# A change to a kernel

A Trainium2 kernel in raw Bass. Each change is traced through the code before it is run; then its result is given, and at the end why.

## The inputs

The reference program's inputs, by name, type and shape:

~~~text
x: float32 [6250, 128]
src: int32 [106250]
dst: int32 [106250]
edge_attr_64: float32 [106250, 64]
edge_weight: float32 [106250]
L0_gnn_We1: float32 [64, 128]
L0_gnn_be1: float32 [128]
L0_gnn_We2: float32 [128, 128]
L0_gnn_be2: float32 [128]
L0_gnn_Wt: float32 [1, 128]
L0_gnn_bt: float32 [128]
L0_gnn_Wn1: float32 [256, 128]
L0_gnn_bn1: float32 [128]
L0_gnn_Wn2: float32 [128, 128]
L0_gnn_bn2: float32 [128]
~~~

## The kernel

This version passes the check below. Parts that the changes do not touch are left out, as marked.

~~~python
from contextlib import ExitStack
import concourse.bass as bass
from concourse import mybir
ALU = mybir.AluOpType
ACT = mybir.ActivationFunctionType
AX_X = mybir.AxisListType.X
F32 = mybir.dt.float32
BF16 = mybir.dt.bfloat16
I32 = mybir.dt.int32
DVE_ENGINE = mybir.EngineType.DVE
PE_ENGINE = mybir.EngineType.PE
ACT_ENGINE = mybir.EngineType.Activation
SP_ENGINE = mybir.EngineType.SP
P = 128
TILES = 4
GE = TILES * P
SG = 4
SE = SG * GE
W = 64
EPS = 1e-5
NEWTON = 3
NEWTON_START = 0x5f375a86
RSTD_STEPS = 3 + 3 * NEWTON
ROOT_BY = 8.0 / 3.0
BT = 4
XCH = 2
RING = 4
PAIR = 2
PE2 = PAIR * GE
EF_LAG, MSG_LAG, H_LAG, SUM_LAG, ADD_LAG, SUPER_LAG = 1, 2, 3, 3, 4, 6
RAW, RAW_BEFORE = 8, 4
ORDER = [0, 2, 1, 3]
# ... lines 33 to 44 stand in the diff
    SUPERS = 1 + E // SE
    G = SUPERS * SG
    SHARED = SUPERS * SE - E
    PAIRS = G // PAIR
    BODY = 4
    SLOTS = PAIR * BODY
    TURNS = SUPERS // 2
    FIRST_TURN = -(-(SPARE.stop + MSG_LAG) // BODY)
    SPAN_TABLES = 4
    SUFFIX_STEPS = next(n for n in range(16) if 1 << n >= SUPERS)
    STEPS = PAIRS + SUPER_LAG - 1
    ROWS = [P, G - P]
    BN = BT * P
    FULL = N // BN
    LAST = N - FULL * BN
    BLOCKS = [(P, BT)] * FULL + [(LAST, 1)]
    CHUNKS = FULL // XCH
    JOBS = BLOCKS + [(P, BT)] * RAW_BEFORE
    ZERO = -(-(N + W) // len(BLOCKS))
    assert C == P and F == 64 and E % SE and SUPERS % 2 == 0 and P < G <= 2 * P
    assert FULL % XCH == 0 and 0 < LAST <= P and 0 < SHARED <= GE
    assert TILES * C == BT * C and BT * C == BN and RAW == 2 * SG == SLOTS and RAW_BEFORE == SG
    table = nc.dram_tensor("node_table", (N, C), F32).ap()
    spans_dram = nc.dram_tensor("spans_dram", (G, 2), I32).ap()
    with ExitStack() as ctx:
        def sb(name, shape, dt=F32):
            return ctx.enter_context(nc.sbuf_tensor(name, shape, dt))
        def psum(name, shape):
            return ctx.enter_context(nc.psum_tensor(name, shape, F32))
        def sem(name):
            return ctx.enter_context(nc.semaphore(name))
        ident = sb("ident", [P, P])
        window_ids = sb("window_ids", [P, W])
        split_ids = sb("split_ids", [P, W1 // IDS, IDS + 1])
        we1 = sb("we1", [P, C])
        we2 = sb("we2", [P, C])
        wn1 = sb("wn1", [P, 2, C])
        wn2 = sb("wn2", [P, C])
        be1_c, be2_c, wt_c, bt_c = (sb(n, [P, 1]) for n in ("be1_c", "be2_c", "wt_c", "bt_c"))
        bn1_all = sb("bn1_all", [P, C])
        bn2_all = sb("bn2_all", [P, C])
        x_sb = sb("x_sb", [P, len(BLOCKS), BT * C])
        staged_own = sb("staged_own", [P, 3, BT * C])
        raw_own = sb("raw_own", [P, RAW - RAW_BEFORE, GE])
        acc = sb("acc", [P, 2, N + W])
        sums, counts = acc[:, 0, :], acc[:, 1, :]
        zero_c = sb("zero_c", [P, 1])
        eps_c, eps_root = sb("eps_c", [P, 1]), sb("eps_root", [P, 1])
        src_rows = sb("src_rows", [P, 2, GE], I32)
        dst_rows = sb("dst_rows", [P, 2, GE], I32)
        span_f = sb("span_f", [P, 2, 2])
        span_i = sb("span_i", [P, 2, 2], I32)
        src_e = sb("src_e", [P, G, TILES], I32)
        raw_e = sb("raw_e", [P, RAW, TILES], I32)
        dst_e = sb("dst_e", [P, G, TILES])
        dst_more = sb("dst_more", [P, TILES])
        spans = sb("spans", [1, G, 2], I32)
        widths = sb("widths", [1, G])
        widest = sb("widest", [1, SUPERS], I32)
        widest_all = sb("widest_all", [1, 1], I32)
        least_from = sb("least_from", [1, 2, 2 * SUPERS])
        lowest = sb("lowest", [1, SUPERS], I32)
        ea = [sb(f"ea{i}", [P, SG, TILES * F]) for i in range(2)]
        ew = [sb(f"ew{i}", [P, SG, GE]) for i in range(2)]
        eaT = sb("eaT", [P, 2, PAIR * 2 * P])
        h1 = sb("h1", [P, 2, PE2])
        tw = sb("tw", [P, 2, PE2])
        efw = sb("efw", [P, 2, PE2])
        gathered = sb("gathered", [P, SLOTS, GE])
        act_fetched = dst_rows[:, 0, 0:2 * C].bitcast(F32).rearrange("p (a c) -> p a c", c=C)
        fetched = sb("fetched", [P, 2, C])
        h = sb("h", [P, SLOTS, GE])
        onehot = sb("onehot", [P, 2, PAIR * TILES, W1])
        onehot_more = sb("onehot_more", [P, TILES, W])
        found = sb("found", [P, BODY, PAIR, 2, W])
        hits_more = sb("hits_more", [P, W])
        ids_f = h[:, 0:4, :].rearrange("p (a b) e -> p a b e", a=2)
        table_sb = ([h1[:, b // 2, b % 2 * GE:(b % 2 + 1) * GE] for b in range(RING)] + [tw[:, 0, 0:GE]]
# ... lines 123 to 130 left out
        psT = psum("psT", [P, PAIR * 2 * P])
# ... lines 132 to 139 left out
        xT_banks = [psT[:, :], psS[:, :]]
        table_banks = [psE[:, 0, :], psE[:, 1, :], psM[:, 0, :], psM[:, 1, :]]
        end_banks = [psT[:, 0:C], psE[:, 1, 0:C], psH[:, 0, 0:C], psH[:, 1, 0:C]]
# ... lines 143 to 171 left out
        eaT_ps, eaT_ready, h1_ps, h1_ready, tw_ready = (
            sem(n) for n in ("eaT_ps", "eaT_ready", "h1_ps", "h1_ready", "tw_ready"))
# ... lines 174 to 211 left out
        def wait(eng, semaphore, value):
            if not (isinstance(value, int) and value <= 0):
                eng.wait_ge(semaphore, value)
        def wait_table(eng):
            for r, n in enumerate((RING, RING, len(BLOCKS) - 2 * RING)):
                eng.wait_ge(table_out[r], 16 * n)
        def live(i, k, lag):
            return not isinstance(i, int) or 0 <= i * BODY + k - lag < PAIRS
        def upto(n):
            return min(n, PAIRS) if isinstance(n, int) else n
        def super_at(i, k):
            return i * 2 + (k - SUPER_LAG) // 2
        def super_live(i, k):
            return k % 2 == 0 and (not isinstance(i, int) or 0 <= super_at(i, k) < SUPERS)
# ... lines 226 to 290 left out
        def numbers_of(engine, p, parts):
            g = p * PAIR + PAIR - 1
            return nc.values_load_multi_w_load_instructions(
                src_rows[g % P:g % P + 1, g // P, :].rearrange("a (j p) -> a j p", j=TILES)
                [:, ORDER[TILES - 1], parts.start:parts.stop], engines=(engine,), min_val=0, max_val=N - 1,
# ... lines 296 to 304 left out
            n = p if p < SPARE.start else p - len(SPARE)
            return gather_in[n % BODY][part], n // BODY * (16 * PART[part])
        def added_for(p):
            if p >= CLOSE_FROM:
                return p - 1
            if p in SPARE:
                return RAW_BEFORE // PAIR + p - SPARE.start + 1
            return max(p - (BODY - 1) - (len(SPARE) if p < SPARE.stop + BODY else 0), 0)
        def by_group(a):
            return [a[E - SE:E].rearrange("(g e) -> g e", e=GE),
                    a[0:(P - SG) * GE].rearrange("(g e) -> g e", e=GE),
                    a[(P - SG) * GE:(G - SG) * GE].rearrange("(g e) -> g e", e=GE)]
        col, row = "(c a) -> c a", "(a c) -> a c"
        loads_first = [(wn1[:, :, :], Wn1.rearrange("(a k) c -> k a c", k=P)),
                       (bn1_all[:, :], bn1.rearrange(row, a=1).to_broadcast([P, C]))]
        loads_act = [(we1[0:F, :], We1), (we1[F:2 * F, :], We1), (be1_c[:, :], be1.rearrange(col, a=1)),
                     (we2[:, :], We2)]
        loads_sp = [(bt_c[:, :], bt.rearrange(col, a=1)), (wt_c[:, :], Wt.rearrange("a c -> c a")),
                    (be2_c[:, :], be2.rearrange(col, a=1))]
        loads_late = [(wn2[:, :], Wn2), (bn2_all[:, :], bn2.rearrange(row, a=1).to_broadcast([P, C]))]
        N_WEIGHTS = len(loads_act) + len(loads_sp)
        @block.sync
        def _(sp):
            def load_x(c):
                sp.dma_start(x_sb[:, c * XCH:(c + 1) * XCH, :],
                             x_blocks[:, c * XCH:(c + 1) * XCH, :]).then_inc(x_in[c], 16)
            def load_rows(tile, a, landed):
                last, first, second = by_group(a)
                for to, of in ((tile[0:SG, 0, :], last), (tile[SG:P, 0, :], first), (tile[0:ROWS[1], 1, :], second)):
                    sp.dma_start(to, of).then_inc(landed, 16)
            def edges_of(n):
                return (E - SE if n < 2 else (n // 2 - 1) * SE) + n % 2 * PE2
            def load_edges(n):
                of = edge_attr[bass.ds(edges_of(n), PE2), :]
                to = ea[n // 2 % 2][:, n % 2 * PAIR:(n % 2 + 1) * PAIR, :]
                if n < RAW // PAIR:
                    sp.dma_start(to, of.rearrange("(g p j) f -> p g (j f)", p=P, j=TILES)).then_inc(ea_in[n % BODY], 16)
                else:
                    sp.dma_start(to.rearrange("p g (j f) -> p (g j) f", j=TILES),
                                 of.rearrange("(t p) f -> p t f", p=P)).then_inc(ea_in[n % BODY], 16)
            def load_weights_of(n):
                sp.dma_start(ew[n // 2 % 2][:, n % 2 * PAIR:(n % 2 + 1) * PAIR, :].rearrange("p g e -> p (g e)"),
                             edge_weight[bass.ds(edges_of(n), PE2)].rearrange("(a e) -> a e", a=1).to_broadcast([P, PE2]))\
                    .then_inc(ew_in[n % BODY], 16)
            def load_raw_e(n, a, b):
                part = src[E - SE:E] if a < SG else src[0:SE]
                sp.dma_start(raw_e[:, a:b, :], part.rearrange("(g p j) -> p g j", p=P, j=TILES)
                             [:, a % SG:(b - 1) % SG + 1, :]).then_inc(raw_e_in[n], 16)
            load_raw_e(0, 0, 2)
            for c in range(CHUNKS):
                load_x(c)
                if c == 1:
                    load_raw_e(1, 2, 4)
                if c == 3:
                    load_raw_e(2, 4, 8)
                    load_rows(src_rows, src, src_in)
            sp.dma_start(x_sb[0:LAST, FULL, 0:C], x_last).then_inc(x_in[CHUNKS], 16)
            load_rows(dst_rows, dst, dst_in)
            for to, of in loads_sp:
                sp.dma_start(to, of).then_inc(weights_in, 16)
            for b, (rows, n) in enumerate(BLOCKS):
                sp.wait_ge(table_ready, b + 1)
                sp.dma_start(table_blocks[:, b, :] if b < FULL else table_last,
                             table_sb[b][0:rows, 0:n * C]).then_inc(table_out[min(b // RING, 2)], 16)
                if b == RING:
                    load_edges(0)
                    load_edges(1)
            load_weights_of(0)
            load_weights_of(1)
            sp.wait_ge(span_ready, 2)
            for r in range(2):
                sp.dma_start(spans_dram[r * P:r * P + ROWS[r], :], span_i[0:ROWS[r], r, :]).then_inc(span_out, 16)
            load_edges(2)
            load_edges(3)
            sp.wait_ge(span_out, 32)
            sp.dma_start(spans[:, :, :], spans_dram.rearrange("(a g) k -> a g k", a=1)).then_inc(spans_in, 16)
            for to, of in loads_late:
                sp.dma_start(to, of).then_inc(late_in, 16)
# ... lines 383 to 396 stand in the diff
                        .then_inc(rows_in[f % 2], 16)
            for n in range(BODY, PAIRS):
                sp.wait_ge(eaT_ps, n - BODY + 1)
                load_edges(n)
                if n == BODY:
                    sp.wait_ge(src_in, 48)
                fetch_rows(n)
                sp.wait_ge(tw_ready, n - BODY + 1)
                load_weights_of(n)
            for n in range(PAIRS, FETCHED[-1] + 4):
                fetch_rows(n)
            sp.wait_ge(last.y_done, 1)
            sp.dma_start(out_last, x_sb[0:LAST, FULL, 0:C]).then_inc(y_out, 16)
        @block.gpsimd
        def _(pool):
            pool.memset(ident[:, :], 0.0).then_inc(ident_ready, 1)
            pool.wait_ge(ident_ready, 1)
            pool.affine_select(out=ident[:, :], in_=ident[:, :], compare_op=ALU.not_equal, fill=1.0,
                               base=0, pattern=[[-1, P]], channel_multiplier=1).then_inc(ident_ready, 1)
            pool.iota(window_ids[:, :], pattern=[[1, W]], base=0, channel_multiplier=0,
                      allow_small_or_imprecise_dtypes=True).then_inc(window_ids_ready, 1)
            pool.iota(split_ids[:, :, :], pattern=[[IDS, W1 // IDS], [1, IDS + 1]], base=0, channel_multiplier=0,
                      allow_small_or_imprecise_dtypes=True).then_inc(window_ids_ready, 1)
            pool.memset(eps_c[:, :], ROOT_BY * ROOT_BY * EPS).then_inc(zero_ready, 1)
            pool.memset(zero_c[:, :], 0.0).then_inc(zero_ready, 1)
            def gather_rows(to, rows, index, landed, by=16):
                pool.indirect_dma_start(to, None, rows, bass.IndirectOffsetOnAxis(index, 0)).then_inc(landed, by)
            for g in range(RAW):
                if g % 2 == 0 and g <= SG:
                    pool.wait_ge(raw_e_in[g // 2], 16)
                for t in range(TILES):
                    gather_rows(raw_rows[g][:, t * C:(t + 1) * C], x, raw_e[:, g, ORDER[t]:ORDER[t] + 1], raw_in[g])
            pool.wait_ge(src_e_ready, 2)
            wait_table(pool)
            for p in range(RAW // PAIR, PAIRS):
                if p >= RAW // PAIR + BODY:
                    pool.wait_ge(pre_ready, added_for(p))
                    pool.nop(nofuse=True)
                for q in range(PAIR):
                    for t in range(TILES):
                        if p in FETCHED + ACT_FETCHED and q * TILES + t == PAIR * TILES - 1:
                            continue
                        if p < PAIRS - 1:
                            landed = landing(p, 0 if q * TILES + t < PART[0] else 1)[0]
                        else:
                            landed = last_gather_in[0 if q == 0 else 1 + t]
                        gather_rows(rows_of(p)[:, q, t * C:(t + 1) * C], table,
                                    src_e[:, p * PAIR + q, t:t + 1], landed,
                                    32 if p in FETCHED + ACT_FETCHED and q * TILES + t == PAIR * TILES - 2 else 16)
        @block.scalar
        def _(act):
            for to, of in loads_first:
                act.dma_start(to, of).then_inc(wn1_in, 16)
            for to, of in loads_act:
                act.dma_start(to, of).then_inc(weights_in, 16)
            act.wait_ge(zero_ready, 2)
            nc.scalar.activation(shift[:, 0:1], zero_c[:, :], ACT.Sigmoid).then_inc(full.y_done, 1)
            def zero_counts(b):
                at = slice(b * ZERO, min(N + W, (b + 1) * ZERO))
                nc.scalar.activation(counts[:, at], zero_c[:, :].to_broadcast([P, at.stop - at.start]), ACT.Copy)\
                    .then_inc(tables_zero, 1)
            for b, (rows, n) in enumerate(JOBS):
                act.wait_ge(xT_ps, b + 1)
                wait(act, table_ps, b - (RING - 1))
                nc.scalar.activation(xT[:, b % RING, 0:n, 0:rows],
                                     xT_banks[b % 2].rearrange("p (t n) -> p t n", t=BT)[:, 0:n, 0:rows],
                                     ACT.Copy).then_inc(xT_ready, 1)
                if b < len(BLOCKS):
                    zero_counts(b)
            act.wait_ge(weights_in, 16 * N_WEIGHTS)
            blocks = count_blocks(act, "act_blocks")
            act_staged = count_blocks(act, "act_staged")
            def copy_sums(g, k):
                act.wait_ge(sum_ps, g + 1)
                nc.scalar.activation(found[:, k % BODY, :, 0, :], pair_sums, ACT.Copy).then_inc(sums_ready, 1)
            def place_rows(p):
                act.wait_ge(pre_ready, p - (BODY - 1))
                to = rows_of(p)[:, PAIR - 1, (TILES - 1) * C:TILES * C]
                if p in FETCHED:
                    f = FETCHED.index(p)
                    act.wait_ge(rows_in[f % 2], (f // 2 + 1) * (16 * P))
                    nc.scalar.activation(to, fetched[:, f % 2, :], ACT.Copy).then_inc(placed, 1)
                else:
                    f = ACT_FETCHED.index(p)
# ... lines 481 to 495 stand in the diff
                        .then_inc(act_rows_in[f % 2], 16)
            def relu(at):
                return nc.scalar.activation(at, at, ACT.Relu)
            def last_step(at):
                copy_sums(PAIRS - 2, PAIRS - 2)
                act.wait_ge(last_pre, 1)
                relu(h[:, at, :]).then_inc(last_h, 1)
                for t in range(TILES):
                    act.wait_ge(last_pre, 2 + t)
                    relu(h[:, at + 1, t * C:(t + 1) * C]).then_inc(last_h, 1)
            def copy_raw(n):
                act.wait_ge(raw_xT_ps, n + 1)
                nc.scalar.activation(raw_xT, raw_bank, ACT.Copy).then_inc(raw_xT_ready, 1)
            def step(i, k):
                s = i * BODY + k
                if s >= PAIRS + 2:
                    if s == PAIRS + 2:
                        last_step((PAIRS - 1) % BODY * PAIR)
                    return
                if live(i, k, ADD_LAG):
                    copy_sums(s - ADD_LAG, k - ADD_LAG)
                if TILE < k <= TILE + BT // 2 and 1 <= i < TURNS:
                    finish_one(act, blocks, low["now"], lambda b: copy_tiles((k - TILE - 1) * 2), False)
                if live(i, k, H_LAG):
                    g = s - H_LAG
                    at = g % BODY * PAIR
                    act.wait_ge(pre_ready, g + 1)
# ... lines 523 to 532 stand in the diff
                if s == 0:
                    act.wait_ge(table_out[0], 16 * RING)
                    relu_h1(s)
                if s == 1:
                    act.wait_ge(table_out[1], 16 * RING)
                if live(i, k, 0):
                    if s < BODY:
                        for n in ([], [0], [1], [2, 3])[s]:
                            weigh(n)
                    else:
                        weigh(s)
                        fetch_rows(s)
                    if 0 < s < BODY:
                        relu_h1(s)
                if s == RAW - RAW_BEFORE - 2:
                    copy_raw(s + 1)
            def weigh(s):
                act.wait_ge(ew_in[s % BODY], s // BODY * 16 + 16)
                wait(act, efw_ready, s - 1)
                of = ew[s // 2 % 2][:, s % 2 * PAIR:(s % 2 + 1) * PAIR, :]
                to = tw[:, s % 2, :]
                if s < RAW // PAIR:
                    to = to.rearrange("c (o q i p) -> c q o i p", o=2, q=PAIR, i=2)
                    of = of.rearrange("c q (p i o) -> c q o i p", i=2, o=2)
                    parts = [(to[:, q, :, :, :], of[:, q, :, :, :]) for q in range(PAIR)]
                else:
                    parts = [(to.rearrange("c (o m p) -> c o m p", o=2, p=P),
                              of.rearrange("c q (i o p) -> c o (q i) p", i=2, o=2))]
                for to, of in parts:
                    made = nc.scalar.activation(to, of, ACT.Sigmoid, bias=bt_c[:, :], scale=wt_c[:, :])
                made.then_inc(tw_ready, 1)
            def relu_h1(s):
                act.wait_ge(h1_ps, s + 1)
                nc.scalar.activation(h1[:, s % 2, :], psH[:, :, :].rearrange("p r e -> p (r e)"), ACT.Relu,
                                     bias=be1_c[:, :]).then_inc(h1_ready, 1)
            def copy_tiles(t):
                nc.scalar.activation(y_rows[:, t:t + 2, :].rearrange("p t c -> p (t c)"), y_ps, ACT.Copy)\
                    .then_inc(y_copied, 1)
            def make_rows(room, b, tiles):
                act.wait_ge(room.shift_ready, b + 1)
                act.nop(nofuse=True)
                for t in tiles:
                    nc.scalar.activation(room.x_at(b, t, 1).rearrange("p a c -> p (a c)"), room.y[:, t, :],
                                         ACT.Identity, bias=shift[:, t:t + 1], scale=rstd[:, t:t + 1])\
                        .then_inc(room.y_done, 1)
            def make_block(b):
                make_rows(full, b, range(BT))
                store_block(b)
            def store_block(b):
                act.wait_ge(full.y_done, b * BT + (BT + full.free))
                act.dma_start(out_blocks[:, bass.ds(b, 1), :], x_sb[:, bass.ds(b, 1), :]).then_inc(y_out, 16)
            def stage(b):
                for to, of in ((staged_counts, counts), (staged_sums, sums)):
                    nc.scalar.activation(to.rearrange("c (t p) -> c t p", t=BT),
                                         of[:, bass.ds(b * BN, BN)].rearrange("c (p t) -> c t p", t=BT), ACT.Copy)\
                        .then_inc(staged, 1)
            def stage_half(b):
                nc.scalar.activation(staged_sums.rearrange("c (t p) -> c t p", t=BT)[:, BT // 2:BT, :],
                                     sums[:, bass.ds(b * BN, BN)].rearrange("c (p t) -> c t p", t=BT)[:, BT // 2:BT, :],
                                     ACT.Copy).then_inc(end_staged, 1)
            def finish(i, k):
                if k == STAGE and 1 <= i <= TURNS:
                    low["before"] = low.get("now")
                if k == STAGE and 1 <= i < TURNS:
                    act.wait_ge(acc_added, (i * BODY - ADD_LAG + 1) * PAIR)
                    low["now"] = lowest_of(ACT_ENGINE, i)
                    finish_one(act, act_staged, low["now"], stage, True)
                if k == ROWS_AT and 2 <= i <= TURNS:
                    finish_one(act, blocks, low["before"], make_block, True)
            low = {}
            straight_line(act, step, finish)
            b = act.snap(blocks, min_val=0, max_val=FULL)
            with act.If(b < FULL):
                b = act.snap(blocks, min_val=0, max_val=FULL - 1)
                nc.scalar.activation(eps_root[:, :], eps_c[:, :], ACT.Sqrt)
                act.wait_ge(acc_added, G)
                stage_half(b)
                act.wait_ge(full.moments_ready, b * BT + BT)
# ... lines 611 to 620 left out
        def _(pe):
            def transpose_ids(a, b):
                rows = ids_f[0:ROWS[b], a, b, :].rearrange("g (j p) -> g j p", j=TILES)
                for q, j in enumerate(ORDER):
                    mm = nc.tensor.transpose(ids_banks[a][b][:, q * P:q * P + ROWS[b]], rows[:, j, :],
                                             ident[0:ROWS[b], 0:ROWS[b]])
                if a == 1 and b == 0:
                    rows = ids_f[0:RAW, a, b, :].rearrange("g (p j) -> g j p", j=TILES)
                    for q, j in enumerate(ORDER):
# ... lines 630 to 672 left out
            def more_windows(m, s, k, wide):
                with pe.If(wide >= W):
                    wait(pe, efw_ready, upto(s - EF_LAG))
                    if isinstance(m, int) and m == SUPERS - 1:
# ... lines 677 to 707 left out
            def step(i, k):
# ... lines 709 to 711 left out
                raw = isinstance(i, int) and i == 0
                if k == TILE and not (isinstance(i, int) and not 1 <= i < TURNS):
# ... lines 714 to 717 left out
                if live(i, k, 0):
                    wait(pe, eaT_ready, s)
                    pe.wait_ge(ea_in[k], i * 16 + 16)
                    for q in range(PAIR):
                        for a in range(2):
                            mm = nc.tensor.transpose(psT[:, (q * 2 + a) * P:(q * 2 + a + 1) * P],
                                                     ea[k // 2][:, k % 2 * PAIR + q, a * P:(a + 1) * P], ident[:, :])
                    mm.then_inc(eaT_ps, 1)
# ... lines 726 to 732 left out
                late_sums = isinstance(i, int) and s in (SUM_LAG, PAIRS + 1)
                if not late_sums:
                    sums_step(i, k, s)
                if live(i, k, MSG_LAG):
                    g = s - MSG_LAG
                    if isinstance(i, int) and g == PAIRS - 1:
                        pe.wait_ge(pre_ready, PAIRS - 1)
                    if raw and k == MSG_LAG:
                        pe.wait_ge(dst_e_ready, 2)
                    pe.wait_ge(efw_ready, g + 1)
                    for q in range(PAIR):
                        for t in range(TILES):
                            at = t // 2 * (PAIR * 2) + q * 2 + t % 2
                            of = slice(at * P, (at + 1) * P)
                            mm = nc.tensor.matmul(psM[:, q, t * P:(t + 1) * P], efw[:, (k - MSG_LAG) % 2, of],
# ... lines 748 to 753 left out
                if live(i, k, 0):
                    follow_gathers(s, 0)
                    pe.wait_ge(eaT_ready, s + 1)
# ... lines 757 to 760 left out
                    for a in range(2):
                        mm = nc.tensor.matmul(psH[:, a, :], we1[a * F:(a + 1) * F, :],
                                              eaT[a * F:(a + 1) * F, k % 2, :], start=True, stop=True)
                    mm.then_inc(h1_ps, 1)
                if raw and k in (0, 2):
                    raw_product(k)
                if live(i, k, EF_LAG):
# ... lines 768 to 780 left out
            def sums_step(i, k, s):
                if live(i, k, SUM_LAG) and not (isinstance(i, int) and s - SUM_LAG == PAIRS - 1):
                    pe.wait_ge(h_ready, s - SUM_LAG + 1)
                if TILE <= k < TILE + BT // 2 and not (isinstance(i, int) and not 1 <= i < TURNS):
                    finish_one(pe, blocks, low["now"], lambda b: node_tiles(b, (k - TILE) * 2), k > TILE)
                if live(i, k, SUM_LAG):
                    g = s - SUM_LAG
                    if isinstance(i, int) and g == PAIRS - 1:
# ... lines 789 to 814 left out
            def follow_gathers(s, part):
                p = s - MSG_LAG
                if isinstance(p, int) and RAW // PAIR <= p < PAIRS - 1:
                    landed, count = landing(p, part)
                    pe.wait_ge(landed, count)
# ... lines 820 to 864 left out
        def _(dve):
# ... lines 866 to 871 left out
            def find_spans(b):
                for n, op in enumerate((ALU.min, ALU.max)):
# ... lines 874 to 945 left out
            def find_hits(to, dst_at):
                tiles = to.shape[1]
                return nc.vector.tensor_tensor(
                    to, window_ids[:, :].rearrange("p (a w) -> p a w", a=1).to_broadcast([P, tiles, W]),
                    dst_at.rearrange("p (t a) -> p t a", a=1).to_broadcast([P, tiles, W]), ALU.is_equal)
# ... lines 951 to 958 left out
            def more_windows(m, s, wide):
                with dve.If(wide >= W):
                    dve.wait_ge(acc_added, upto(s - ADD_LAG) * PAIR)
                    if isinstance(s, int) and s > PAIRS + 1:
                        dve.wait_ge(last_counted, 2 * PAIR)
                    for q in range(SG):
                        lo, hi = span_of(DVE_ENGINE, m * SG + q)
                        with dve.If(hi - lo >= W):
                            dve.reg_add(wide_groups, wide_groups, 1)
                            nc.vector.tensor_scalar(dst_more[:, :], dst_of(m * SG + q), -float(W), None, ALU.add)\
                                .then_inc(more_first, 1)
                            dve.wait_ge(more_first, dve.snap(wide_groups, min_val=1))
                            dve.nop(nofuse=True)
                            with dve.Fori(lo + W, hi + 1, W) as at:
                                dve.reg_add(windows, windows, 1)
                                n = dve.snap(windows, min_val=1)
                                find_hits(onehot_more[:, :, :], dst_more[:, :]).then_inc(more_onehot, 1)
                                dve.wait_ge(more_onehot, n)
                                nc.vector.tensor_scalar(dst_more[:, :], dst_more[:, :], -float(W), None, ALU.add)\
                                    .then_inc(more_moved, 1)
                                add_tiles(hits_more[:, :], onehot_more[:, :, :]).then_inc(more_hits, 1)
                                dve.wait_ge(more_hits, n)
                                add_at(counts, at, hits_more[:, :]).then_inc(more_counted, 1)
                                dve.wait_ge(more_sum, n)
                                add_at(sums, at, psE[:, 0, 0:W]).then_inc(more_added, 1)
                                dve.wait_ge(more_moved, n)
                                dve.wait_ge(more_counted, n)
                                dve.wait_ge(more_added, n)
            ahead = {}
            def make_pre(to, of, rows):
                return nc.vector.tensor_tensor(to, of, rows, ALU.add)
            def hot(g, k, q):
                dst = dst_of(g * PAIR + q)
                for t in range(TILES):
                    made = nc.vector.tensor_scalar(
                        onehot[:, (k - MSG_LAG) % 2, q * TILES + t, :].rearrange("p (a b) -> p a b", b=IDS),
                        split_ids[:, :, 0:IDS], dst[:, t:t + 1], None, ALU.is_equal)
                made.then_inc(onehot_ready, 1)
            def hits(g, k):
                dve.wait_ge(onehot_ready, (g + 1) * PAIR)
                nc.vector.tensor_reduce(
                    found[:, (k - MSG_LAG) % BODY, :, 1, :],
                    onehot[:, (k - MSG_LAG) % 2, :, 0:W].rearrange("p (q t) w -> p q w t", q=PAIR), AX_X, ALU.add)\
                    .then_inc(hits_ready, 1)
            def second_layer(g, k):
                dve.wait_ge(ef_ps, g + 1)
                nc.vector.scalar_tensor_tensor(efw[:, (k - EF_LAG) % 2, :],
                                               psE[:, :, :].rearrange("p r e -> p (r e)"), be2_c[:, :],
                                               tw[:, (k - EF_LAG) % 2, :], ALU.add, ALU.mult)\
                    .then_inc(efw_ready, 1)
            def first_layer(g, k):
                dve.wait_ge(h1_ps, g + 1)
                nc.vector.tensor_scalar(h1[:, k % 2, :], psH[:, :, :].rearrange("p r e -> p (r e)"), be1_c[:, :], 0.0,
                                        ALU.add, ALU.max).then_inc(h1_ready, 1)
            def pre(g, i, k):
                place = (k - MSG_LAG) % BODY
                at = slice(place * PAIR, (place + 1) * PAIR)
                dve.wait_ge(msg_ps, g + 1)
                if isinstance(g, int) and g < RAW // PAIR:
                    rows = raw_pairs[g]
                    if g < RAW_BEFORE // PAIR:
                        dve.wait_ge(table_ready, len(BLOCKS) + (g + 1) * PAIR)
                    else:
                        dve.wait_ge(raw_ready, (g + 1) * PAIR - RAW_BEFORE)
                else:
                    slot = (place - len(SPARE)) % BODY * PAIR
                    rows = rows_of(g) if isinstance(g, int) else gathered[:, slot:slot + PAIR, :]
                    for part in range(2):
                        landed, count = (landing(g, part) if isinstance(g, int)
                                         else (gather_in[slot // PAIR][part], (i - 1) * (16 * PART[part])))
                        dve.wait_ge(landed, count)
                make_pre(h[:, at, :], psM[:, :, :], rows).then_inc(pre_ready, 1)
            def step(i, k):
                s = i * BODY + k
                if isinstance(i, int) and s == RAW - RAW_BEFORE - 1:
                    add_raw_bias(s)
                if checked[DVE_ENGINE] and super_live(i, k):
                    more_windows(super_at(i, k), s, widest_of(DVE_ENGINE, super_at(i, k)))
                    if isinstance(i, int) and super_at(i, k) == SUPERS - 1:
                        stage_first_counts()
# ... lines 1039 to 1044 stand in the diff
                    dve.wait_ge(sums_ready, g + 1)
                    wait(dve, acc_added, g * PAIR)
                    add_found(lows[0], (k - ADD_LAG) % BODY, 0).then_inc(acc_added, 1)
                if live(i, k, MSG_LAG):
                    g = s - MSG_LAG
                    if isinstance(g, int) and g == 0:
                        dve.wait_ge(dst_e_ready, 2)
                    hot(g, k, 0)
                if live(i, k, ADD_LAG):
                    g = s - ADD_LAG
                    dve.wait_ge(acc_added, g * PAIR + 1)
                    add_found(lows[1], (k - ADD_LAG) % BODY, 1).then_inc(acc_added, 1)
                if live(i, k, MSG_LAG):
                    hot(s - MSG_LAG, k, 1)
                    hits(s - MSG_LAG, k)
                if isinstance(i, int) and s == PAIRS:
                    dve.wait_ge(sum_ps, PAIRS - 2)
                    for q in range(PAIR):
                        hot(PAIRS - 1, k + 1, q)
                    hits(PAIRS - 1, k + 1)
                    for n in range(PAIRS - 3, PAIRS):
                        last_lows[n] = least_of(DVE_ENGINE, n * PAIR)
                    second_layer(PAIRS - 1, k)
                    pre(PAIRS - 2, i, k)
                    return
                if isinstance(i, int) and s == 0:
                    for r in range(2):
# ... lines 1072 to 1081 stand in the diff
                    if isinstance(i, int) and s < ADD_LAG:
                        dve.wait_ge(tw_ready, s - EF_LAG + 1)
                    second_layer(s - EF_LAG, k)
                if isinstance(i, int) and s == 1:
                    add_raw_bias(1)
                    find_lowest()
                if k < BODY - 1 and live(i, k + 1, ADD_LAG):
                    ahead[k + 1] = least_of(DVE_ENGINE, (s + 1 - ADD_LAG) * PAIR)
            last_lows = {}
            def last_step(s):
                at = (PAIRS - 1) % BODY * PAIR
                if s == PAIRS + 1:
                    g = s - ADD_LAG
                    dve.wait_ge(sums_ready, g + 1)
                    for q in range(PAIR):
                        dve.wait_ge(acc_added, g * PAIR + q)
                        add_found(last_lows[g][q], g % BODY, q).then_inc(acc_added, 1)
                    dve.wait_ge(hits_ready, PAIRS)
                    for n in range(2 * PAIR):
                        if n == 0:
                            dve.wait_ge(acc_added, (g + 1) * PAIR)
                        else:
                            dve.wait_ge(last_counted, n)
                        g, q = PAIRS - 2 + n // PAIR, n % PAIR
                        add_at(counts, last_lows[g][q], found[:, g % BODY, q, 1, :]).then_inc(last_counted, 1)
                    if not checked[DVE_ENGINE]:
                        stage_first_counts()
                    dve.wait_ge(msg_ps, PAIRS)
                    dve.wait_ge(last_gather_in[0], 16 * TILES)
                    make_pre(h[:, at, :], psM[:, 0, :], rows_of(PAIRS - 1)[:, 0, :]).then_inc(last_pre, 1)
                    for t in range(TILES // 2):
                        pre_tile(at + 1, t)
                if s == PAIRS + 2:
                    dve.wait_ge(sums_ready, PAIRS - 1)
                    for q in range(PAIR):
                        add_sums(PAIRS - 2, q, found[:, (PAIRS - 2) % BODY, q, 0, :])
                    for t in range(TILES // 2, TILES):
                        pre_tile(at + 1, t)
                if s == PAIRS + 3:
                    for q in range(PAIR):
                        dve.wait_ge(sum_ps, PAIRS + q)
                        add_sums(PAIRS - 1, q, last_sums[q])
            def add_sums(g, q, of):
                dve.wait_ge(acc_added, g * PAIR + q)
                add_at(sums, last_lows[g][q], of).then_inc(acc_added, 1)
            def pre_tile(at, t):
                of = slice(t * C, (t + 1) * C)
                dve.wait_ge(last_gather_in[1 + t], 16)
                make_pre(h[:, at, of], psM[:, 1, of], rows_of(PAIRS - 1)[:, 1, of]).then_inc(last_pre, 1)
            def add_raw_bias(n):
                dve.wait_ge(raw_ps, n + 1)
                add_bias(raw_rows[RAW_BEFORE + n], raw_bank).then_inc(raw_ready, 1)
            blocks = count_blocks(dve, "dve_blocks")
            def stage_one(b, to, of):
                nc.vector.tensor_copy(to.rearrange("c (t p) -> c t p", t=BT),
                                      of[:, bass.ds(b * BN, BN)].rearrange("c (p t) -> c t p", t=BT))\
                    .then_inc(staged, 1)
            def stage(b):
                stage_one(b, staged_counts, counts)
                stage_one(b, staged_sums, sums)
            def stage_first_counts():
                b = dve.snap(blocks, min_val=0, max_val=FULL)
                with dve.If(b < FULL):
                    dve.wait_ge(last_counted, 2 * PAIR)
                    dve.nop(nofuse=True)
                    stage_one(dve.snap(blocks, min_val=0, max_val=FULL - 1), staged_counts, counts)
            def make_y(room, b, n, product):
                nc.vector.scalar_tensor_tensor(room.y, room.x_at(b, 0, n), 2.0, product,
                                               ALU.mult, ALU.add).then_inc(room.y_ready, 1)
                dve.wait_ge(room.y_ready, b + 1)
                dve.nop(nofuse=True)
                for t in range(n):
                    nc.vector.bn_stats(room.stats[:, t, :], room.y[:, t, :]).then_inc(room.stats_ready, 1)
            def moments(room, b, n):
                dve.wait_ge(room.stats_ready, b * n + n)
                dve.nop(nofuse=True)
                for t in range(n):
                    nc.vector.bn_aggr(mean_var[0:room.rows, room.at, :][:, t, :], room.stats[:, t, :])\
# ... lines 1160 to 1216 left out
            def finish(i, k):
                if k == SCALE and not (isinstance(i, int) and not 2 <= i <= TURNS):
                    finish_one(dve, blocks, lowest_of(DVE_ENGINE, i - 1), block_scale, True)
                if k == STAGE and not (isinstance(i, int) and not 1 <= i < TURNS):
                    low["now"] = lowest_of(DVE_ENGINE, i)
                if k == Y and not (isinstance(i, int) and not 1 <= i < TURNS):
# ... lines 1223 to 1285 left out
def kernel(**inputs):
# ... lines 1287 to 1292 left out
    for name in _INS:
        a = _np.ascontiguousarray(inputs[name])
        arrays[f"in_{name}"] = a
        args.append(nc.dram_tensor(f"in_{name}", a.shape, _mybir.dt.from_np(a.dtype), kind="ExternalInput").ap())
    shape, dtype = _OUT
    args.append(nc.dram_tensor("out_y", shape, _mybir.dt.from_np(_np.dtype(dtype)), kind="ExternalOutput").ap())
# ... lines 1299 to 1301 left out
~~~

## The check

Each version is built for the chip and then run in the instruction-level simulator with its race detector on. The run must end, and the outputs must be finite and agree with the reference within bounds. A version can fail by a data race, a semaphore race, a deadlock, NaN or inf, wrong values, a read of memory that it has not written, or a refusal by the build. The simulator fills memory that was never written with NaN and refuses most reads of bytes that still belong to an earlier tile. The race detector takes semaphore waits and drains, with what follows from them, as order. Queue order serves between TensorE's matmuls and transposes, except in the row-tile case below; on another engine it does not order a compute instruction's write after an earlier compute instruction's read, whatever the distance. It also counts as data races, when nothing orders them, two engines on one PSUM bank and 32-partition quadrant, reads included; two matmuls from different row tiles of one tiling mode into one bank and quadrant; and two Pool instructions in which different Q7 cores both read or both write the same 16 partitions, the cores being counted from each operand's start partition. A wait on an engine's compute instruction covers its earlier compute instructions. Most reads of SBUF or PSUM bytes last written under another tensor's name are refused, padding included.

## Change 1, to the kernel above

~~~diff
--- before.py
+++ after.py
@@ -33,12 +33,23 @@
 SRC_AT = 7
 W1, IDS = W + 1, 13
 PART = (6, PAIR * TILES - 6)
-CLOSE_FROM = 20
+CLOSE_FROM = 40
 SPARE = range(8, 10)
-FETCH_ROWS, FETCH_STEPS = 16, 8
-FETCHED = list(range(14, 103, FETCH_STEPS))
-ACT_ROWS, ACT_STEPS, ACT_FROM = 12, 11, 6
-ACT_FETCHED = [p + (p in FETCHED) for p in range(ACT_FROM + ACT_STEPS, 102, ACT_STEPS)]
+def row_steps(first, tiles):
+    steps, ends = {}, []
+    for f, rows in enumerate(tiles):
+        for n, count in enumerate(rows):
+            at = sum(rows[:n])
+            steps[first + n] = (f, range(at, at + count))
+        first += len(rows)
+        ends.append(first)
+        assert sum(rows) == P
+    return steps, ends
+EVEN, DENSE = 8 * [16], 3 * [20, 16] + [20]
+FETCH_STEPS, FETCHED = row_steps(10, [EVEN] + 4 * [DENSE, DENSE, EVEN])
+FETCHED = [n + 4 - 8 for n in FETCHED]
+ACT_STEPS, ACT_FETCHED = row_steps(5, [16 * [8]] + 9 * [[16, 12, 16, 12, 16, 12, 16, 12, 16]])
+ACT_FETCHED = [p + (p in FETCHED) for p in ACT_FETCHED]
 def gnn_kernel(nc, x, src, dst, edge_attr, edge_weight, We1, be1, We2, be2, Wt, bt, Wn1, bn1, Wn2, bn2, out):
     N, C = x.shape
     E, F = edge_attr.shape
@@ -383,14 +394,13 @@
             load_weights_of(2)
             load_weights_of(3)
             def fetch_rows(n):
-                f, at = divmod(n - (FETCHED[0] - FETCH_STEPS + 4), FETCH_STEPS)
-                if not 0 <= f < len(FETCHED) or at * FETCH_ROWS >= P:
+                if n not in FETCH_STEPS:
                     return
-                if f == 0 and at == 0:
+                f, parts = FETCH_STEPS[n]
+                if f == 0 and parts.start == 0:
                     wait_table(sp)
-                if at == 0 and f > 1:
+                if parts.start == 0 and f > 1:
                     sp.wait_ge(placed, f - 1)
-                parts = range(at * FETCH_ROWS, min((at + 1) * FETCH_ROWS, P))
                 rows = numbers_of(SP_ENGINE, FETCHED[f], parts)
                 for part, row in zip(parts, rows):
                     sp.dma_start(fetched[part:part + 1, f % 2, :], table[bass.ds(row, 1), :])\
@@ -481,15 +491,14 @@
                     act.wait_ge(act_rows_in[f % 2], (f // 2 + 1) * (16 * P))
                     nc.scalar.activation(to, act_fetched[:, f % 2, :], ACT.Copy).then_inc(act_placed, 1)
             def fetch_rows(s):
-                f, at = divmod(s - ACT_FROM, ACT_STEPS)
-                if not 0 <= f < len(ACT_FETCHED) or at * ACT_ROWS >= P:
+                if s not in ACT_STEPS:
                     return
-                if f == 0 and at == 0:
+                f, parts = ACT_STEPS[s]
+                if f == 0 and parts.start == 0:
                     act.wait_ge(src_in, 48)
                     wait_table(act)
-                if at == 0 and f > 1:
+                if parts.start == 0 and f > 1:
                     act.wait_ge(act_placed, f - 1)
-                parts = range(at * ACT_ROWS, min((at + 1) * ACT_ROWS, P))
                 rows = numbers_of(ACT_ENGINE, ACT_FETCHED[f], parts)
                 for part, row in zip(parts, rows):
                     act.dma_start(act_fetched[part:part + 1, f % 2, :], table[bass.ds(row, 1), :])\
@@ -523,10 +532,8 @@
                     relu(h[:, at:at + PAIR, :].rearrange("p q e -> p (q e)")).then_inc(h_ready, 1)
                 if s - 1 in FETCHED + ACT_FETCHED:
                     place_rows(s - 1)
-                if live(i, k, 0):
+                if s < BODY:
                     act.wait_ge(eaT_ps, s + 1)
-                    if s > BODY:
-                        act.wait_ge(h1_ps, s - 1)
                     nc.scalar.activation(eaT[:, k % 2, :], psT[:, :], ACT.Copy).then_inc(eaT_ready, 1)
                 if s < RAW - RAW_BEFORE - 1:
                     copy_raw(s)
@@ -1039,6 +1046,9 @@
                 if isinstance(i, int) and s > PAIRS:
                     last_step(s)
                     return
+                if live(i, k, 0) and not (isinstance(i, int) and s < BODY):
+                    dve.wait_ge(eaT_ps, s + 1)
+                    nc.vector.tensor_copy(eaT[:, k % 2, :], psT[:, :]).then_inc(eaT_ready, 1)
                 if live(i, k, ADD_LAG):
                     g = s - ADD_LAG
                     lows = ahead.pop(k) if k in ahead else least_of(DVE_ENGINE, g * PAIR)
@@ -1072,10 +1082,10 @@
                         dve.wait_ge(dst_ps, 1 + r)
                         spread(dst_e, 1, r, dst_e_ready)
                     add_raw_bias(0)
+                if live(i, k, MSG_LAG):
+                    pre(s - MSG_LAG, i, k)
                 if live(i, k, 0) and not (isinstance(i, int) and s < BODY):
                     first_layer(s, k)
-                if live(i, k, MSG_LAG):
-                    pre(s - MSG_LAG, i, k)
                 if isinstance(i, int) and s == 2:
                     add_raw_bias(2)
                 if live(i, k, EF_LAG):
~~~

### Trace

1. The hunks in diff order.
 - `CLOSE_FROM` goes from 20 to 40. `row_steps` now builds `FETCH_STEPS`/`FETCHED` for SP and `ACT_STEPS`/`ACT_FETCHED` for ACT.
 - SP `fetch_rows` takes its partition ranges from the dictionary. It touches `fetched`, `rows_in` and `placed`.
 - ACT `fetch_rows` does the same with `act_fetched`, `act_rows_in` and `act_placed`.
 - ACT copies `psT` to `eaT` only for `s < BODY`. Its waits on `eaT_ps` and `h1_ps` go for later steps.
 - DVE gains `tensor_copy(eaT[:, k % 2, :], psT)` for s >= 4, incrementing `eaT_ready`.
 - DVE runs `pre` before `first_layer`.

2. `CLOSE_FROM`. For p = 20..39, `added_for(p)` is now p-3. Pair p reuses the four-pair ring slot of p-4, whose reader is `pre(p-4)`, giving `pre_ready` = p-3. For p = 20 the Pool queue waits for 17, and `pre(16)` is the 17th increment. The PE's `follow_gathers` acts only for an integer p. In the `Fori` branch, with `FIRST_TURN` = ceil(12/4) = 3, the first integer pairs end at 9, so there the changed range is waited on by DVE alone. The slot reuse is ordered.

3. DVE's `eaT` write after PE's read. Slot s%2 was read by the first-layer matmul of s-2. For s >= 5, DVE has passed `first_layer(s-1)`, whose `h1_ps >= s` covers it. For s = 4, DVE step 3 ran `second_layer(2)` with `ef_ps >= 3`. PE issues that product at step 3, after h1(3), so h1(2) is covered. PE rewrites `psT` only after `wait(pe, eaT_ready, s)`. The operands are fp32, PSUM to SBUF, which is legal on VectorE.

4. Can ACT's and DVE's increments of `eaT_ready` mix? ACT gives 1..4. DVE's fifth follows `eaT_ps >= 5`, and PE's step 4 transposes follow `eaT_ready >= 4`. Every ACT increment therefore comes before DVE's first one.

5. The removed ACT copy also carried order for `tw` and the placed rows. DVE waits on `tw_ready` only for s < 4. At step s, does `second_layer(s-1)` still see `weigh(s-1)`? PE's `sums_step` at step s waits `h_ready >= s-2`, which ACT increments in its step s, after `weigh(s-1)`. The ef product follows on PE, and DVE waits `ef_ps >= s`. The path survives.
 For placed rows, `place_rows(p)` runs at ACT step p+1. PE at step p+2 waits `h_ready >= p`, incremented at ACT step p+2, before msg(p). `pre(p)` waits `msg_ps >= p+1`. This path survives too.

6. Does `pre` ahead of `first_layer` form a cycle? `pre(s-2)` needs msg(s-2), which needs `efw_ready >= s-1` from DVE step s-1. PE's h1(s) needs `eaT_ready >= s+1`, given at the top of DVE step s. Both are behind DVE's position. PE's wide-window branch needs its place in the step, and that call is in left-out lines, so no finding rests on it.

7. SP's table by hand. `EVEN` is 8*16 = 128. `DENSE` is 3*36+20 = 128 in 7 steps. Starting at 10, the ends are 18, 25, 32, 40, 47, 54, 62, 69, 76, 84, 91, 98, 106. Subtracting 4 gives `FETCHED` = 14, 21, 28, 36, 43, 50, 58, 65, 72, 80, 87, 94, 102. The third tile starts at n = 25 and needs `placed >= 1`, given at ACT step 15. The buffers alternate with correct counts, 16*P per use.

8. ACT's table by hand. The first tile is 16*8 = 128 over steps 5..20, end 21. Each later tile is 5*16+4*12 = 128 in 9 steps. The ends are 21, 30, 39, 48, 57, 66, 75, 84, 93, 102. The collision rule adds one where p is in `FETCHED`: 21 becomes 22, and 102 becomes 103. `ACT_FETCHED` is 22, 30, 39, 48, 57, 66, 75, 84, 93, 103. At step 5, `act_fetched` overlays `dst_rows`; ACT has then waited `pre_ready >= 3`, past DVE's `dst_e` work.

9. Is 103 an ordinary pair? `PAIRS` = 2*SUPERS with SUPERS even, so it is a multiple of 4. The old SP tail `range(PAIRS, FETCHED[-1] + 4)` was range(PAIRS, 106), and its last tile used steps 98..105, which the tail exists to finish. The old limits, 103 for SP and 102 plus at most one for ACT, both cap p at 102. A multiple of 4 above 102 and below 106 is 104, so `PAIRS` = 104 and pair 103 is `PAIRS - 1`. The old ACT list ended at 95.

10. Pool at p = 103. The test `p in FETCHED + ACT_FETCHED and q * TILES + t == PAIR * TILES - 1` fires at q = 1, t = 3 and continues. No gather is issued there. For this pair, `landed = last_gather_in[0 if q == 0 else 1 + t]`. At q = 1, t = 2 the doubled increment of 32 goes to `last_gather_in[3]`. `last_gather_in[4]` gets its only increment from the skipped t = 3 gather. In ordinary pairs the skipped and doubled gathers share the part-1 semaphore, so 32 keeps the total; here they do not share one.

11. DVE at the end. At s = PAIRS+2, `for t in range(TILES // 2, TILES): pre_tile(at + 1, t)` reaches t = 3 and executes `dve.wait_ge(last_gather_in[1 + t], 16)`, that is `last_gather_in[4] >= 16`. `place_rows(103)` increments `act_placed`, not this semaphore. The wait is never met, `last_pre` stops short of 5, and ACT's `last_step` stops at `last_pre >= 2 + 3`.

12. Weighing. The `eaT` move and the lost ACT waits close through `h_ready`, `ef_ps` and `msg_ps`. SP now loads up to 20 row numbers at once, and the Trainium skill does not say how many registers that may take, so it stays a small build risk. The missing increment holds on every schedule given `PAIRS` = 104, which is inferred from the old limits. The forecast is a hang near the end of the run, with DVE waiting for the last tile's gather.

Verdict before the run: it deadlocks (chance of passing: 14 in 100).

### Result

The version failed with a semaphore race.

~~~text
SemaphoreRace: DVE (I-42566) waits for semaphore $157 last_gather_in3 >= 16, which can be met part-way through Pool (I-14909) (incremented it to 32): on hardware the wait may pass before all of it has landed.
~~~

## Trying a fix

Step 10 found it: pair 103 is in `ACT_FETCHED`, so its t = 2 gather adds 32 to `last_gather_in[3]`, the message's `last_gather_in3`, where DVE's `pre_tile` waits for 16. Ending ACT's last tile at 101 avoids both the doubled increment and step 11's missing one.

~~~diff
--- before.py
+++ after.py
@@ -49,5 +49,5 @@
 FETCH_STEPS, FETCHED = row_steps(10, [EVEN] + 4 * [DENSE, DENSE, EVEN])
 FETCHED = [n + 4 - 8 for n in FETCHED]
-ACT_STEPS, ACT_FETCHED = row_steps(5, [16 * [8]] + 9 * [[16, 12, 16, 12, 16, 12, 16, 12, 16]])
+ACT_STEPS, ACT_FETCHED = row_steps(5, [16 * [8]] + 8 * [[16, 12, 16, 12, 16, 12, 16, 12, 16]] + [EVEN])
 ACT_FETCHED = [p + (p in FETCHED) for p in ACT_FETCHED]
 def gnn_kernel(nc, x, src, dst, edge_attr, edge_weight, We1, be1, We2, be2, Wt, bt, Wn1, bn1, Wn2, bn2, out):
~~~

The ends become 21, 30 and so on to 93, then 101, which `FETCHED` does not hold, so pair 103 gathers every tile with increments of 16. The last tile fetches 128 rows in steps 93 to 100 and is placed at step 102, before `msg(101)`; its buffer waits for `act_placed >= 8`, given at step 85. Groups stay at 16 rows or fewer on ACT. The main risk is a fault in left-out lines that the early stop hid. Chance of passing: 84 in 100.

The patched version passed the check.

The passing run confirms that, without a fetched tile in pair 103, the semaphore race is gone and no other fault shows; the patched version was not run on a chip. The patch cures the fault and keeps both tables and all ten ACT tiles. It gives up the nine-step shape of the last tile and the ACT fetch for pair 103, whose last gather Pool issues again. `row_steps` still accepts an end that falls on the last pair.

## Why change 1 failed

A wait that a gather's increment of 32 can help to meet must count the whole of it. The Trainium skill (DMA: Bandwidth & Descriptors) says that Pool adds the excess over 16 itself and that a partial count does not tell which bytes landed, so a chip could pass the wait too early. Before the change no fetched pair was the last one, where each tile of the second group (q = 1) has its own semaphore.

The trace in hindsight. Step 11 went wrong. Step 10 had already written that "the doubled increment of 32 goes to `last_gather_in[3]`", but did not compare it with its wait. Step 11 then took only the t = 3 trip of `for t in range(TILES // 2, TILES)`. The t = 2 trip comes first and waits on exactly that semaphore; the trace passed over it. Running the loop in order would have shown the race before the hang.

The missing increment of `last_gather_in[4]` is real in the printed code but lies later on DVE; no run shows it. The patched version does not have it, since the t = 3 gather is issued for pair 103. The recounts of steps 7 to 9 hold. Step 5's path for placed rows does not reach pair 103: at step `PAIRS + 1`, `late_sums` keeps `sums_step` from running ahead of the message product. DVE's wait `sums_ready >= 102` orders that pair's placed rows instead, since ACT makes that increment after `place_rows(103)`.

To carry over. When a schedule of special pairs is regenerated, check whether an entry falls on a pair whose skipped and doubled gathers do not share a semaphore, as in the last pair here. Compare each DMA's whole increment with every wait that it can help to meet, since a wait for 16 that one DMA's 32 alone meets is a race even before a later wait can hang.
